# A change to a kernel

A Trainium2 kernel in Tile for eight cores. Each change is traced through the code before it is run; then its result is given, and at the end why.

## The inputs

From the reference program:

~~~python
kernel_name = 'mk_seq_preln_d1_jaxref_r4_a006e2'
~~~

The reference program's inputs, by name, type and shape, before any split over the cores:

~~~text
L0_attn_x: bfloat16 [2, 2048, 256]
L0_attn_wq: bfloat16 [256, 256]
L0_attn_bq: bfloat16 [256]
L0_attn_wk: bfloat16 [256, 256]
L0_attn_bk: bfloat16 [256]
L0_attn_wv: bfloat16 [256, 256]
L0_attn_bv: bfloat16 [256]
L0_attn_wo: bfloat16 [256, 256]
L0_attn_bo: bfloat16 [256]
L0_attn_w3d: bfloat16 [3, 256]
L0_attn_b3d: bfloat16 [3]
L0_ffn_gate_w: bfloat16 [8, 256]
L0_ffn_gate_bias: bfloat16 [8]
L0_ffn_w1: bfloat16 [8, 256, 256]
L0_ffn_w3: bfloat16 [8, 256, 256]
L0_ffn_w2: bfloat16 [8, 256, 256]
L0_ffn_sw1: bfloat16 [512, 256]
L0_ffn_sw3: bfloat16 [512, 256]
L0_ffn_sw2: bfloat16 [256, 512]
~~~

## The kernel

This version passes the check below.

~~~python
from concourse import mybir
import concourse.bass as bass
from concourse.replica_groups import PhysicalAddress, get_dma_mask_from_physical, logical_to_physical_core_id
BF = mybir.dt.bfloat16
F32 = mybir.dt.float32
ACT = mybir.ActivationFunctionType
OP = mybir.AluOpType
AX = mybir.AxisListType
GROUPS = [list(range(8))]
def input_shard_spec():
    return {"L0_attn_x": ("core_a", None, None)}
def kernel(tc, ins, outs):
    nc = tc.nc
    out = outs[0]
    ins = {k: v[tuple(slice(None) for _ in v.shape)] for k, v in ins.items()}
    x = ins["L0_attn_x"][0]
    EN = mybir.EngineType
    with (
        tc.sbuf_pool(name="const", bufs=1) as cp,
        tc.sbuf_pool(name="work", bufs=2) as wk,
        tc.psum_pool(name="pab", bufs=4) as pab,
        tc.psum_pool(name="pacc", bufs=2) as pacc,
        tc.psum_pool(name="pmisc", bufs=2) as pmisc,
        tc.manual_schedule(engines={EN.Activation, EN.DVE, EN.PE, EN.Pool}),
    ):
        def bank(name="bank", dt=F32, shape=None):
            return pab.tile(shape or [128, 512 if dt == F32 else 1024], dt, name=name, tag="bank")
        def acc(name="acc", shape=None):
            return pacc.tile(shape or [128, 512], F32, name=name, tag="acc")
        def misc(dt=F32, shape=None):
            return pmisc.tile(shape or [128, 512 if dt == F32 else 1024], dt, name="misc", tag="misc")
        xk = cp.tile([128, 16, 256], BF, name="xk")
        xv = x.rearrange("(t p) d -> p t d", p=128)
        def load_x(eng, g):
            eng.dma_start(out=xk[:, 4 * g:4 * g + 4, :], in_=xv[:, 4 * g:4 * g + 4, :])
        w3n = cp.tile([3, 256], BF, name="w3n")
        won = cp.tile([128, 2, 256], BF, name="won")
        wvn = cp.tile([128, 2, 256], BF, name="wvn")
        nc.scalar.dma_start(out=w3n[:], in_=ins["L0_attn_w3d"])
        load_x(nc.sync, 0)
        load_x(nc.sync, 1)
        load_x(nc.sync, 2)
        load_x(nc.sync, 3)
        nc.sync.dma_start(out=won[:], in_=ins["L0_attn_wo"].rearrange("(t p) d -> p t d", p=128))
        nc.sync.dma_start(out=wvn[:], in_=ins["L0_attn_wv"].rearrange("(t p) d -> p t d", p=128))
        bob = cp.tile([128, 256], BF, name="bob")
        nc.sync.dma_start(out=bob[:], in_=ins["L0_attn_bo"].partition_broadcast(128))
        bvc = cp.tile([128, 2, 1], BF, name="bvc")
        nc.sync.dma_start(out=bvc[:], in_=ins["L0_attn_bv"].rearrange("(t p o) -> p t o", p=128, o=1))
        gwn = cp.tile([8, 256], BF, name="gwn")
        nc.sync.dma_start(out=gwn[:], in_=ins["L0_ffn_gate_w"])
        gbb = cp.tile([128, 8], BF, name="gbb")
        nc.sync.dma_start(out=gbb[:], in_=ins["L0_ffn_gate_bias"].partition_broadcast(128))
        sw1T = cp.tile([128, 2, 512], BF, name="sw1T")
        sw3T = cp.tile([128, 2, 512], BF, name="sw3T")
        sw2T = cp.tile([128, 4, 256], BF, name="sw2T")
        nc.sync.dma_start_transpose(out=sw1T[:], in_=ins["L0_ffn_sw1"])
        nc.sync.dma_start_transpose(out=sw3T[:], in_=ins["L0_ffn_sw3"])
        nc.sync.dma_start_transpose(out=sw2T[:], in_=ins["L0_ffn_sw2"])
        wT = {}
        for k in ("w1", "w3", "w2"):
            wT[k] = [cp.tile([128, 2, 1024], BF, name=f"{k}T{i}") for i in range(2)]
        for i in range(2):
            for k in ("w1", "w3", "w2"):
                src = ins["L0_ffn_" + k].rearrange("e a b -> (e a) b")
                nc.sync.dma_start_transpose(out=wT[k][i][:], in_=src[i * 1024:(i + 1) * 1024, :])
        ident = cp.tile([128, 128], BF, name="ident")
        nc.gpsimd.memset(ident[:], 0.0)
        nc.gpsimd.affine_select(out=ident[:], in_=ident[:], compare_op=OP.not_equal, fill=1.0,
                                base=0, pattern=[[-1, 128]], channel_multiplier=1)
        eps = cp.tile([128, 1], F32, name="eps")
        nc.vector.memset(eps[:], 1e-5)
        dum = cp.tile([128, 1], F32, name="dum")
        nc.scalar.activation(dum[:], eps[:], ACT.Sqrt)
        ones = cp.tile([128, 1], BF, name="ones")
        nc.vector.memset(ones[:], 1.0)
        KR = cp.tile([128, 16, 18], BF, name="KR")
        QR = cp.tile([128, 16, 18], BF, name="QR")
        nc.vector.memset(KR[:, :, 15:18], 1.0)
        nc.vector.memset(QR[:, :, 12:15], 1.0)
        wp = cp.tile([128, 2, 7], BF, name="wp")
        nc.vector.memset(wp[:, :, 6:7], 1.0)
        mhalf = cp.tile([128, 2], F32, name="mhalf")
        nc.vector.memset(mhalf[:], -0.5)
        c_v = nc.vector.partition_id() % 4
        pid_g = nc.gpsimd.partition_id()
        xq = cp.tile([128, 4, 256], BF, name="xq")
        xqv = x.rearrange("(s r c) d -> r s c d", s=4, r=128, c=4)
        nc.gpsimd.dma_start(out=xq[:].unsqueeze(2), in_=xqv[:, :, bass.ds(pid_g % 4, 1), :])
        xT = cp.tile([128, 2, 2048], BF, name="xT")
        xn = cp.tile([128, 16, 256], BF, name="xn")
        ss = cp.tile([128, 16], F32, name="ss")
        KT = cp.tile([128, 2048], BF, name="KT")
        QT = cp.tile([128, 512], BF, name="QT")
        nc.vector.memset(KT[:], 0.0)
        nc.vector.memset(QT[:], 0.0)
        junk_a = cp.tile([128, 256], BF, name="junk_a")
        junk_v = cp.tile([128, 256], BF, name="junk_v")
        def ss_act(t):
            nc.scalar.activation(junk_a[:], xk[:, t, :], ACT.Square, accum_out=ss[:, t:t + 1])
        def ss_dve(t):
            nc.vector.tensor_tensor_reduce(out=junk_v[:], in0=xk[:, t, :], in1=xk[:, t, :], scale=1.0, scalar=0.0,
                                           op0=OP.mult, op1=OP.add, accum_out=ss[:, t:t + 1])
        def trans_x(g, h):
            px = bank("px", BF) if h else misc(BF)
            for t in range(4):
                nc.tensor.transpose(px[:, t * 128:t * 128 + 128], xk[:, 4 * g + t, h * 128:(h + 1) * 128], ident[:])
            (nc.vector.tensor_copy if h and g < 3 else nc.scalar.copy)(xT[:, h, g * 512:(g + 1) * 512], px[:, 0:512])
        pps = {}
        mr = {}
        def normalise_act(b, t0, t1):
            mean, rstd = mr[b]
            nb = wk.tile([128, 8], F32, name="nb")
            nc.vector.scalar_tensor_tensor(out=nb[:], in0=mean[:], scalar=-1.0, in1=rstd[:], op0=OP.mult, op1=OP.mult)
            for t in range(t0, t1):
                nc.scalar.activation(xn[:, 8 * b + t, :], xk[:, 8 * b + t, :], ACT.Identity, bias=nb[:, t:t + 1], scale=rstd[:, t:t + 1])
        def normalise(b, t0=0):
            mean, rstd = mr[b]
            for t in range(t0, 8):
                nc.vector.tensor_scalar(out=xn[:, 8 * b + t, :], in0=xk[:, 8 * b + t, :], scalar1=mean[:, t:t + 1],
                                        scalar2=rstd[:, t:t + 1], op0=OP.subtract, op1=OP.mult)
                yield
        def ss_pool(t0, n):
            sqp = cp.tile([128, n, 256], F32, name=f"sqp{t0}")
            nc.gpsimd.tensor_tensor(out=sqp[:], in0=xk[:, t0:t0 + n, :], in1=xk[:, t0:t0 + n, :], op=OP.mult)
            for w in (128, 64):
                nc.gpsimd.tensor_tensor(out=sqp[:, :, 0:w], in0=sqp[:, :, 0:w], in1=sqp[:, :, w:2 * w], op=OP.add)
            return lambda: nc.vector.reduce_sum(ss[:, t0:t0 + n], sqp[:, :, 0:64], axis=AX.X)
        def pos(g):
            b = g // 2
            if b not in pps:
                pps[b] = acc("ppos", [128, 8, 7])
            for t in range(4 * g, 4 * g + 4):
                for h in range(2):
                    nc.tensor.matmul(pps[b][:, t - 8 * b, :], lhsT=xT[:, h, t * 128:(t + 1) * 128],
                                     rhs=wp[:, h, :], start=h == 0, stop=h == 1)
        def chain(b):
            T = slice(8 * b, 8 * b + 8)
            pp = pps[b]
            def tl(nm, *sh):
                return wk.tile([128, 8, *sh], F32, name=nm)
            mean, m2, var, std, rstd = tl("mean"), tl("m2"), tl("var"), tl("std"), tl("rstd")
            nc.vector.tensor_scalar(out=mean[:], in0=pp[:, :, 6], scalar1=1.0 / 256, scalar2=None, op0=OP.mult)
            yield
            nc.vector.scalar_tensor_tensor(out=m2[:], in0=mean[:], scalar=256.0, in1=mean[:], op0=OP.mult, op1=OP.mult)
            yield
            nc.vector.tensor_tensor(out=var[:], in0=ss[:, T], in1=m2[:], op=OP.max)
            yield
            nc.vector.tensor_tensor(out=var[:], in0=var[:], in1=m2[:], op=OP.subtract)
            nc.scalar.activation(std[:], var[:], ACT.Sqrt, bias=eps[:], scale=1.0 / 256)
            yield
            yield
            nc.vector.reciprocal(rstd[:], std[:])
            mr[b] = (mean, rstd)
            yield
            P6 = tl("P6", 6)
            nc.vector.tensor_tensor(out=P6[:], in0=pp[:, :, 0:6], in1=rstd[:].unsqueeze(2).to_broadcast([128, 8, 6]), op=OP.mult)
            yield
            nc.vector.tensor_copy(KR[:, T, 0:6], P6[:])
            yield
            nc.vector.tensor_tensor(out=KR[:, T, 6:12], in0=P6[:], in1=KR[:, T, 0:6], op=OP.subtract)
            qv = QR[:, T, 0:12].rearrange("p t (a h i) -> p t a h i", a=2, h=2)
            for h in range(2):
                nc.vector.tensor_scalar(out=qv[:, :, :, h, :], in0=KR[:, T, 6 * h:6 * h + 6].rearrange("p t (a i) -> p t a i", a=2),
                                        scalar1=-2.0, scalar2=None, op0=OP.mult)
            yield
            pt, sq, nn, n2 = tl("pt", 3), tl("sq", 3), tl("nn"), tl("n2")
            nc.vector.tensor_tensor(out=pt[:], in0=KR[:, T, 0:3], in1=KR[:, T, 6:9], op=OP.add)
            yield
            nc.vector.scalar_tensor_tensor(out=sq[:], in0=pt[:], scalar=1.0 + 2.0 ** -19, in1=pt[:], op0=OP.mult, op1=OP.mult)
            yield
            nc.vector.reduce_sum(nn[:], sq[:], axis=AX.X)
            yield
            nc.vector.tensor_copy(KR[:, T, 12], nn[:])
            yield
            nc.vector.tensor_tensor(out=n2[:], in0=nn[:], in1=KR[:, T, 12], op=OP.subtract)
            yield
            nc.vector.tensor_copy(KR[:, T, 13], n2[:])
            yield
            nc.vector.tensor_tensor(out=KR[:, T, 14], in0=n2[:], in1=KR[:, T, 13], op=OP.subtract)
            yield
            nc.vector.tensor_copy(QR[:, T, 15:18], KR[:, T, 12:15])
            yield
        def trans_kq(b):
            pk = [bank("pk", BF) for _ in range(2)]
            for t in range(4):
                nc.tensor.transpose(pk[0][0:18, t * 128:(t + 1) * 128], KR[:, 8 * b + t, :], ident[:])
            if b == 0:
                nc.scalar.copy(KT[0:18, 0:512], pk[0][0:18, 0:512])
            pq = bank("pq")
            for t in range(8):
                nc.tensor.matmul(pq[0:18, t * 32:(t + 1) * 32], lhsT=QR[:, 8 * b + t, :], rhs=sel[:], start=True, stop=True)
            for t in range(4):
                nc.tensor.transpose(pk[1][0:18, t * 128:(t + 1) * 128], KR[:, 8 * b + 4 + t, :], ident[:])
            yield
            nc.vector.tensor_copy(QT[0:18, b * 256:(b + 1) * 256], pq[0:18, 0:256])
            yield
            if b:
                nc.vector.tensor_copy(KT[0:18, 1024:1536], pk[0][0:18, 0:512])
            nc.vector.tensor_copy(KT[0:18, b * 1024 + 512:b * 1024 + 1024], pk[1][0:18, 0:512])
            yield
        def cols(H, kt):
            full = 4 if H == 0 else 12
            if kt < full:
                return kt * 256, 256, H * 256
            return full * 256 + (kt - full) * 128, 128, H * 256 + 128
        NKT = (8, 16)
        NC = (1536, 3584)
        Dm = [cp.tile([128, NC[H]], F32, name=f"D{H}") for H in range(2)]
        Em = [cp.tile([128, NC[H]], BF, name=f"E{H}") for H in range(2)]
        def dist(H, banks=()):
            kt = 0
            banks = list(banks)
            while kt < NKT[H]:
                pg = banks.pop(0)() if banks else bank("pdist")
                o0, n, _ = cols(H, kt)
                for off in range(0, 512, n):
                    _, _, qo = cols(H, kt)
                    nc.tensor.matmul(pg[:, off:off + n], lhsT=KT[:, kt * 128:(kt + 1) * 128],
                                     rhs=QT[:, qo:qo + n], start=True, stop=True)
                    kt += 1
                nc.scalar.activation(Dm[H][:, o0:o0 + 512], pg[:], ACT.Sqrt)
                yield
        woT = cp.tile([128, 2, 256], BF, name="woT")
        gwT = cp.tile([128, 2, 8], BF, name="gwT")
        Wvo = cp.tile([128, 2, 256], BF, name="Wvo")
        bias = cp.tile([128, 256], F32, name="bias")
        xr = cp.tile([128, 4, 256], F32, name="xr")
        def weights_pe():
            pw2 = misc(BF)
            for h in range(2):
                for o in range(2):
                    nc.tensor.transpose(pw2[:, h * 256 + o * 128:h * 256 + (o + 1) * 128],
                                        won[:, o, h * 128:(h + 1) * 128], ident[:])
            for h in range(2):
                nc.tensor.transpose(pw2[:, 512 + h * 8:512 + h * 8 + 8], gwn[:, h * 128:(h + 1) * 128], ident[0:8, 0:8])
            yield
            nc.scalar.copy(woT[:].rearrange("p h o -> p (h o)"), pw2[:, 0:512])
            nc.scalar.copy(gwT[:].rearrange("p h e -> p (h e)"), pw2[:, 512:528])
            yield
        def weights_vo():
            pm = misc()
            for dh in range(2):
                for h in range(2):
                    nc.tensor.matmul(pm[:, dh * 256:(dh + 1) * 256], lhsT=wvn[:, h, dh * 128:(dh + 1) * 128],
                                     rhs=woT[:, h, :], start=h == 0, stop=h == 1)
            yield
            nc.vector.tensor_copy(Wvo[:].rearrange("p h o -> p (h o)"), pm[:])
            yield
        def weights_bias():
            pb = acc("pb")
            for h in range(2):
                nc.tensor.matmul(pb[:, 0:256], lhsT=bvc[:, h, :].to_broadcast([128, 128]), rhs=woT[:, h, :],
                                 start=h == 0, stop=h == 1)
            nc.vector.tensor_tensor(out=bias[:], in0=pb[:, 0:256], in1=bob[:], op=OP.add)
            for h in range(2):
                nc.gpsimd.tensor_tensor(out=xr[:, 2 * h:2 * h + 2, :], in0=xq[:, 2 * h:2 * h + 2, :],
                                        in1=bias[:].unsqueeze(1).to_broadcast([128, 2, 256]), op=OP.add)
        wsum = cp.tile([3, 1], F32, name="wsum")
        nc.vector.reduce_sum(wsum[:], w3n[:], axis=AX.X)
        wmean = cp.tile([3, 1], F32, name="wmean")
        nc.vector.tensor_scalar(out=wmean[:], in0=wsum[:], scalar1=1.0 / 256, scalar2=None, op0=OP.mult)
        w3c = cp.tile([3, 256], BF, name="w3c")
        nc.vector.tensor_scalar(out=w3c[:], in0=w3n[:], scalar1=wmean[:], scalar2=None, op0=OP.subtract)
        sel = cp.tile([128, 32], BF, name="sel")
        nc.vector.tensor_copy(sel[:].unsqueeze(2), ident[:].rearrange("p (r c) -> p r c", c=4)[:, :, bass.ds(c_v, 1)])
        ss_act(0)
        ss_act(1)
        fin6 = ss_pool(6, 2)
        ss_dve(2)
        trans_x(0, 0)
        pw = acc("pw", [128, 2, 4])
        for h in range(2):
            nc.tensor.matmul(pw[:, h, 0:3], lhsT=w3c[:, h * 128:(h + 1) * 128], rhs=ident[0:3, 0:3], start=True, stop=True)
        nc.vector.tensor_copy(wp[:, :, 0:3], pw[:, :, 0:3])
        nc.vector.tensor_copy(wp[:, :, 3:6], pw[:, :, 0:3])
        trans_x(0, 1)
        ss_act(4)
        ss_dve(3)
        trans_x(1, 0)
        trans_x(1, 1)
        ss_act(5)
        fin6()
        ss_fin = ss_pool(12, 4)
        stair = cp.tile([128, 904], BF, name="stair")
        nc.gpsimd.memset(stair[:], 1.0)
        nc.gpsimd.affine_select(out=stair[:], in_=stair[:], compare_op=OP.is_ge, fill=0.0,
                                base=-384, pattern=[[1, 904]], channel_multiplier=-1)
        tie = cp.tile([128, 8], F32, name="tie")
        nc.gpsimd.iota(tie[:], pattern=[[1, 8]], base=0, channel_multiplier=0, allow_small_or_imprecise_dtypes=True)
        mask = cp.tile([128, 4, 128], BF, name="mask")
        for j in range(4):
            nc.gpsimd.tensor_copy(
                mask[:, j, :].unsqueeze(2),
                stair[:, 384 - 128 * j:384 - 128 * j + 512].rearrange("p (r c) -> p r c", c=4)[:, :, bass.ds(pid_g % 4, 1)])
        res = [cp.tile([128, 2, 8, 256], BF, name=f"res{H}") for H in range(2)]
        for H in range(2):
            nc.gpsimd.memset(res[H][:, :, 1:8, :], 0.0)
        pos(0)
        trans_x(2, 0)
        pos(1)
        c0, c1 = chain(0), chain(1)
        for _ in range(4):
            next(c0)
        trans_x(2, 1)
        trans_x(3, 0)
        for _ in range(3):
            next(c0)
        trans_x(3, 1)
        next(c0)
        pos(2)
        pos(3)
        for t in range(8, 12):
            ss_act(t)
        next(c0)
        next(c0)
        for _ in range(2):
            next(c0)
        normalise_act(0, 0, 1)
        next(c1)
        next(c0)
        next(c1)
        for _ in c0:
            pass
        ss_fin()
        wpe, wvo = weights_pe(), weights_vo()
        next(wpe)
        kq0, kq1 = trans_kq(0), trans_kq(1)
        next(kq0)
        next(c1)
        next(kq0)
        next(c1)
        next(kq0)
        next(wpe)
        for _ in dist(0):
            pass
        next(wvo)
        n0 = normalise(0, 1)
        next(c1)
        next(c1)
        for _ in c1:
            next(n0, None)
        gbt = cp.tile([128, 8], F32, name="gbt")
        nc.vector.scalar_tensor_tensor(out=gbt[:], in0=tie[:], scalar=-1e-7, in1=gbb[:], op0=OP.mult, op1=OP.add)
        weights_bias()
        warm = bank("warm")
        for _ in range(4):
            nc.tensor.matmul(warm[:], lhsT=xT[:, 0, 0:128], rhs=xT[:, 0, 0:512], start=True, stop=True)
        next(kq1)
        for _ in n0:
            pass
        x2 = cp.tile([128, 4, 256], F32, name="x2")
        x2T = [cp.tile([128, 2, 256], BF, name=f"x2T{H}") for H in range(2)]
        gates = {}
        def exps(H):
            kt = 0
            while kt < NKT[H]:
                o0, n, _ = cols(H, kt)
                k = 2 if H and kt < 4 else 4
                o1 = o0 + k * n
                nc.scalar.activation(Em[H][:, o0:o1], Dm[H][:, o0:o1], ACT.Exp, scale=-0.25)
                kt += k
        def masks(H, slots=(0, 1)):
            for s in slots:
                o0, n, _ = cols(H, 4 * (2 * H + s))
                v = Em[H][:, o0:o0 + 4 * n].rearrange("p (k n) -> p k n", k=4)[:, :, 0:128]
                nc.vector.tensor_tensor(out=v, in0=v, in1=mask[:], op=OP.mult)
        def attend(H):
            pu = acc("pu")
            pd = misc(F32, [128, 2])
            last = NKT[H] - 1
            for kt in range(NKT[H]):
                o, n, qo = cols(H, kt)
                q0 = qo - H * 256
                for h in range(2):
                    nc.tensor.matmul(pu[:, h * 256 + q0:h * 256 + q0 + n], lhsT=xn[:, kt, h * 128:(h + 1) * 128],
                                     rhs=Em[H][:, o:o + n], start=kt == 0 and h == 0, stop=kt == last and h == 1)
                for s in range(q0 // 128, 2):
                    e0 = o + s * 128 - q0
                    nc.tensor.matmul(pd[:, s:s + 1], lhsT=Em[H][:, e0:e0 + 128], rhs=ones[:],
                                     start=kt == 0 and s == 0, stop=kt == last and s == 1)
                yield
            rden = wk.tile([128, 2], F32, name="rden")
            ub = [wk.tile([128, 2, 128], BF, name=f"ub{s}") for s in range(2)]
            for s in range(2):
                nc.vector.tensor_copy(ub[s][:], pu[:].rearrange("p (h s q) -> p h s q", h=2, s=2)[:, :, s, :])
            nc.vector.reciprocal(rden[:], pd[:])
            yield
            po = [misc(F32, [128, 256]) for _ in range(2)]
            for s in range(2):
                for h in range(2):
                    nc.tensor.matmul(po[s][:], lhsT=ub[s][:, h, :], rhs=Wvo[:, h, :], start=h == 0, stop=h == 1)
            yield
            st2 = wk.tile([128, 2, 6], F32, name="st2")
            mv = wk.tile([128, 2, 2], F32, name="mv")
            for s in range(2):
                nc.vector.scalar_tensor_tensor(out=x2[:, 2 * H + s, :], in0=po[s][:],
                                               scalar=rden[:, s:s + 1], in1=xr[:, 2 * H + s, :], op0=OP.mult, op1=OP.add)
                yield
            for s in range(2):
                nc.vector.bn_stats(out=st2[:, s, :], in_=x2[:, 2 * H + s, :])
                yield
            for s in range(2):
                nc.vector.bn_aggr(out=mv[:, s, :], in_=st2[:, s, :])
            yield
            r2 = wk.tile([128, 2], F32, name="r2")
            ve = wk.tile([128, 2], F32, name="ve")
            nc.vector.tensor_scalar(out=ve[:], in0=mv[:, :, 1], scalar1=1e-5, scalar2=None, op0=OP.add)
            nc.gpsimd.tensor_tensor(out=r2[:], in0=ve[:], in1=mhalf[:], op=OP.pow)
            yield
            x2n = wk.tile([128, 2, 256], BF, name="x2n")
            for s in range(2):
                nc.vector.tensor_scalar(out=x2n[:, s, :], in0=x2[:, 2 * H + s, :], scalar1=mv[:, s, 0:1],
                                        scalar2=r2[:, s:s + 1], op0=OP.subtract, op1=OP.mult)
                yield
            pt2 = misc(BF)
            for h in range(2):
                for s in range(2):
                    nc.tensor.transpose(pt2[:, h * 256 + s * 128:h * 256 + s * 128 + 128],
                                        x2n[:, s, h * 128:(h + 1) * 128], ident[:])
            (nc.scalar.copy if H else nc.vector.tensor_copy)(x2T[H][:].rearrange("p h q -> p (h q)"), pt2[:, 0:512])
            yield
            pl = misc(F32, [128, 2, 8])
            for s in range(2):
                for h in range(2):
                    nc.tensor.matmul(pl[:, s, :], lhsT=x2T[H][:, h, s * 128:(s + 1) * 128], rhs=gwT[:, h, :],
                                     start=h == 0, stop=h == 1)
            def t28(nm, dt=F32):
                return wk.tile([128, 2, 8], dt, name=nm)
            def bc(v):
                return v.unsqueeze(2).to_broadcast([128, 2, 8])
            yield
            mx = wk.tile([128, 2], F32, name="mx")
            nc.vector.reduce_max(mx[:], pl[:], axis=AX.X)
            yield
            lg, si, dd, ex, sc, sb, m8 = (t28(nm) for nm in ("lg", "si", "dd", "ex", "sc", "sb", "m8"))
            gt = t28("gt")
            nc.vector.scalar_tensor_tensor(out=lg[:], in0=pl[:], scalar=-1.0, in1=bc(mx[:]), op0=OP.add, op1=OP.subtract)
            nc.scalar.activation(si[:], lg[:], ACT.Silu)
            yield
            nc.vector.tensor_tensor(out=dd[:], in0=lg[:], in1=si[:], op=OP.subtract)
            yield
            nc.vector.reciprocal(dd[:], dd[:])
            yield
            nc.vector.tensor_tensor(out=ex[:], in0=si[:], in1=dd[:], op=OP.mult)
            yield
            sm = wk.tile([128, 2], F32, name="sm")
            rs = wk.tile([128, 2], F32, name="rs")
            nc.vector.reduce_sum(sm[:], ex[:], axis=AX.X)
            yield
            for s in range(2):
                nc.vector.scalar_tensor_tensor(out=sb[:, s, :], in0=gbt[:], scalar=sm[:, s:s + 1], in1=ex[:, s, :],
                                               op0=OP.mult, op1=OP.add)
            nc.vector.reciprocal(rs[:], sm[:])
            yield
            for s in range(2):
                nc.vector.max(out=m8[:, s, :], in_=sb[:, s, :])
            nc.vector.tensor_tensor(out=sc[:], in0=ex[:], in1=bc(rs[:]), op=OP.mult)
            yield
            for s in range(2):
                nc.vector.scalar_tensor_tensor(out=gt[:, s, :], in0=sb[:, s, :], scalar=m8[:, s, 1:2], in1=sc[:, s, :],
                                               op0=OP.is_ge, op1=OP.mult)
            gates[H] = gt
            yield
        ov = out.rearrange("b (s r c) d -> b s r (c d)", s=4, r=128, c=4)
        def store(H, s, engines):
            for b in range(2):
                engines[b].dma_start(out=ov[b, 2 * H + s],
                                     in_=res[H][:, s, 4 * b:4 * b + 4, :].rearrange("p c d -> p (c d)"))
        def send(cc, H, slots):
            for arm in tc.SwitchCoreId([EN.Pool], n=128):
                rank = arm.logical % 8
                root = arm.logical - rank
                phys = [logical_to_physical_core_id(root + r, arm.node_id_4) for r in range(8)]
                masks_ = [get_dma_mask_from_physical(phys[r], phys[0]) for r in range(8)]
                to = PhysicalAddress.from_phys(phys[0], node_id=arm.node_id_4)
                if not rank and H == 0:
                    cc.wait_entry_barrier(synchronizes=[])
                for s in slots:
                    if rank:
                        cc.remote_dma(res[H][:, s, rank, :], res[H][:, s, 0, :], remote_sem=cc.sems[2 * H + s],
                                      pid=to.pnc, routing_id=to.rid, dma_engine_mask=masks_[rank])
                    else:
                        cc.wait_inc(cc.sems[2 * H + s], sum(m.bit_count() for m in masks_[1:]), acquire=[res[H][:, s, 1:8, :]])
        def ffn(H, s0, ns, lag, pool, merge, order):
            py = {}
            hs, ab_ = {}, {}
            lead = order[0] == 0
            yd = cp.tile([128, ns, 256], F32, name=f"yd{H}{s0}")
            yp = cp.tile([128, ns, 256], F32, name=f"yp{H}{s0}")
            nq = 128 * ns
            Q = slice(s0 * 128, s0 * 128 + nq)
            xs = x2[:, 2 * H + s0:2 * H + s0 + ns, :]
            final = res[H][:, s0:s0 + ns, 0, :]
            def up(r):
                ab = [bank("pa"), bank("pb")]
                e = order[r]
                for which in range(2):
                    for it in range(2):
                        for kh in range(2):
                            if e < 0:
                                w = (sw1T, sw3T)[which][:, kh, (2 * (e + 2) + it) * 128:(2 * (e + 2) + it + 1) * 128]
                            else:
                                w = wT[("w1", "w3")[which]][e // 4][:, kh, (e % 4) * 256 + it * 128:(e % 4) * 256 + it * 128 + 128]
                            nc.tensor.matmul(ab[which][:, it * nq:(it + 1) * nq], lhsT=w, rhs=x2T[H][:, kh, Q],
                                             start=kh == 0, stop=kh == 1)
                ab_[r] = ab
            def act(r):
                ab = ab_.pop(r)
                n = 2 * nq
                s_ = wk.tile([128, 512], BF, name="sil", bufs=3)
                nc.scalar.activation(s_[:, 0:n], ab[0][:, 0:n], ACT.Silu)
                h_ = wk.tile([128, 512], BF, name="hh", bufs=4)
                hs[r] = h_
                nc.vector.tensor_tensor(out=h_[:, 0:n], in0=s_[:, 0:n], in1=ab[1][:, 0:n], op=OP.mult)
                yield
            def down(r):
                h_ = hs.pop(r)
                e = order[r]
                py[e] = py.pop(-2) if e == -1 else acc("py")
                for it in range(2):
                    for tt in range(ns):
                        if e < 0:
                            w = sw2T[:, 2 * (e + 2) + it, :]
                        else:
                            w = wT["w2"][e // 4][:, it, (e % 4) * 256:(e % 4 + 1) * 256]
                        nc.tensor.matmul(py[e][:, tt * 256:(tt + 1) * 256], lhsT=h_[:, it * nq + tt * 128:it * nq + tt * 128 + 128],
                                         rhs=w, start=e != -1 and it == 0 and tt == 0, stop=e != -2 and it == 1 and tt == ns - 1)
            def collect(r):
                e = order[r]
                if e == -2:
                    return
                p = py.pop(e)
                g = gates[H]
                if e == -1:
                    nc.vector.tensor_tensor(out=final if r == 9 else yd[:], in0=p[:, 0:256 * ns].rearrange("p (s d) -> p s d", s=ns),
                                            in1=yd[:] if r == 9 else xs, op=OP.add)
                elif e in pool:
                    z = yp if e == pool[0] and not lead else wk.tile([128, ns, 256], F32, name=f"z{ns}")
                    for tt in range(ns):
                        nc.scalar.activation(z[:, tt, :], p[:, tt * 256:(tt + 1) * 256], ACT.Copy, scale=g[:, s0 + tt, e:e + 1])
                    if lead or e != pool[0]:
                        nc.gpsimd.tensor_tensor(out=yp[:], in0=xs if e == pool[0] else yp[:], in1=z[:], op=OP.add)
                    if r == 9:
                        nc.gpsimd.tensor_tensor(out=final, in0=yd[:], in1=yp[:], op=OP.add)
                else:
                    for tt in range(ns):
                        nc.vector.scalar_tensor_tensor(out=final[:, tt, :] if r == 9 else yd[:, tt, :], in0=p[:, tt * 256:(tt + 1) * 256],
                                                       scalar=g[:, s0 + tt, e:e + 1], in1=yp[:, tt, :] if lead and e == len(pool) else yd[:, tt, :],
                                                       op0=OP.mult, op1=OP.add)
                if e == merge:
                    nc.vector.tensor_tensor(out=yd[:], in0=yd[:], in1=yp[:], op=OP.add)
            up(0)
            yield
            yield from act(0)
            for r in range(1, 10):
                up(r)
                yield
                if r >= lag:
                    down(r - lag)
                yield
                yield from act(r)
                if r >= lag:
                    collect(r - lag)
                yield
            for r in range(10 - lag, 10):
                down(r)
                yield
                collect(r)
                yield
        def go(g, n=1):
            for _ in range(n):
                next(g, None)
        exps(0)
        masks(0, (0,))
        aA, aB = attend(0), attend(1)
        go(aA, 2)
        next(kq1)
        masks(0, (1,))
        for _ in kq1:
            pass
        d1 = dist(1, [lambda: bank("pdist")] * 4 + [acc])
        n1 = normalise(1)
        fA = ffn(0, 0, 2, 2, (0, 2, 4, 5, 6, 7), None, (-2, -1, *range(8)))
        f2 = ffn(1, 0, 1, 2, (1, 3), 5, (-2, -1, *range(8)))
        f3 = ffn(1, 1, 1, 2, (0,), None, (*range(8), -2, -1))
        go(d1, 1)
        go(aA, 1)
        go(d1, 1)
        go(aA, 1)
        go(d1, 1)
        go(wvo)
        go(n1, 2)
        go(aA, 2)
        go(d1, 1)
        go(aA, 2)
        go(d1, 3)
        for _ in d1:
            raise AssertionError
        exps(1)
        go(n1, 2)
        go(aA)
        go(aA)
        warm = bank("warm")
        for _ in range(9):
            nc.tensor.matmul(warm[:], lhsT=xT[:, 0, 0:128], rhs=xT[:, 0, 0:512], start=True, stop=True)
        go(aA, 6)
        go(n1, 3)
        go(aB, 4)
        go(aA, 2)
        go(aA)
        masks(1, (0,))
        go(aB, 2)
        go(aA)
        go(fA)
        go(aB, 2)
        go(aA, 2)
        go(n1)
        masks(1, (1,))
        go(aB, 2)
        go(aA, 3)
        go(fA, 2)
        go(aA, 4)
        go(aB, 4)
        go(fA, 3)
        go(aB, 2)
        go(fA, 2)
        go(aB)
        go(fA, 2)
        go(fA, 2)
        go(aB)
        go(fA, 2)
        go(aB, 2)
        go(fA, 3)
        go(aB, 2)
        go(fA)
        go(aB, 2)
        go(fA, 4)
        go(fA, 3)
        go(aB, 2)
        go(fA)
        go(fA, 3)
        go(aB)
        go(fA)
        go(fA)
        go(aB, 3)
        go(fA, 2)
        go(aB, 2)
        go(fA)
        go(fA, 3)
        go(aB, 2)
        go(fA)
        go(f2)
        go(fA)
        go(f2)
        go(aB)
        go(f2)
        go(fA, 2)
        go(f2, 2)
        go(aB, 2)
        go(f2)
        go(f2, 4)
        go(fA)
        go(f2, 4)
        with tc.collective(replica_groups=GROUPS, shared_outs=[res[0][:], res[1][:]], sems=4) as cc:
            send(cc, 0, (0, 1))
            for s in range(2):
                store(0, s, (nc.sync, nc.sync))
            for _ in aB:
                raise AssertionError
            go(f2, 24)
            go(f3)
            go(f2)
            go(f3)
            go(f2)
            go(f3)
            go(f2)
            go(f3, 3)
            go(f2)
            send(cc, 1, (0,))
            store(1, 0, (nc.sync, nc.sync))
            for _ in f3:
                pass
            nc.sync.dma_start(out=ov[0, 3][:, 0:256], in_=res[1][:, 1, 0, :])
            send(cc, 1, (1,))
            nc.sync.dma_start(out=ov[1, 3], in_=res[1][:, 1, 4:8, :].rearrange("p c d -> p (c d)"))
            nc.scalar.dma_start(out=ov[0, 3][:, 256:1024], in_=res[1][:, 1, 1:4, :].rearrange("p c d -> p (c d)"))
~~~

## The check

Each version is built for the chip and then run in the instruction-level simulator with its race detector on. The run must end, and the outputs must be finite and agree with the reference within bounds. A version can fail by a data race, a semaphore race, a deadlock, NaN or inf, wrong values, a read of memory that it has not written, or a refusal by the build. The simulator fills memory that was never written with NaN and refuses most reads of bytes that still belong to an earlier tile. Tile gives a tile its slot at its first write; tiles of one tag take their slots in the order in which the code first writes them, while other ready work may be reordered; a deadlock over slots is found when the kernel is built.

## Change 1, to the kernel above

~~~diff
--- before.py
+++ after.py
@@ -80,6 +80,9 @@
         nc.vector.memset(QR[:, :, 12:15], 1.0)
         wp = cp.tile([128, 2, 7], BF, name="wp")
         nc.vector.memset(wp[:, :, 6:7], 1.0)
+        onef = cp.tile([128, 1], F32, name="onef")
+        nc.vector.memset(onef[:], 1.0)
+        esum = cp.tile([128, 256], F32, name="esum")
         mhalf = cp.tile([128, 2], F32, name="mhalf")
         nc.vector.memset(mhalf[:], -0.5)
         c_v = nc.vector.partition_id() % 4
@@ -367,7 +370,7 @@
                 nc.vector.tensor_tensor(out=v, in0=v, in1=mask[:], op=OP.mult)
         def attend(H):
             pu = acc("pu")
-            pd = misc(F32, [128, 2])
+            pd = None if H else misc(F32, [128, 2])
             last = NKT[H] - 1
             for kt in range(NKT[H]):
                 o, n, qo = cols(H, kt)
@@ -375,7 +378,12 @@
                 for h in range(2):
                     nc.tensor.matmul(pu[:, h * 256 + q0:h * 256 + q0 + n], lhsT=xn[:, kt, h * 128:(h + 1) * 128],
                                      rhs=Em[H][:, o:o + n], start=kt == 0 and h == 0, stop=kt == last and h == 1)
-                for s in range(q0 // 128, 2):
+                if H:
+                    if kt == 1:
+                        nc.gpsimd.tensor_tensor(out=esum[:], in0=Em[H][:, 0:256], in1=Em[H][:, 256:512], op=OP.add)
+                    elif kt > 1:
+                        nc.gpsimd.tensor_tensor(out=esum[:, q0:256], in0=esum[:, q0:256], in1=Em[H][:, o:o + n], op=OP.add)
+                for s in range(q0 // 128, 0 if H else 2):
                     e0 = o + s * 128 - q0
                     nc.tensor.matmul(pd[:, s:s + 1], lhsT=Em[H][:, e0:e0 + 128], rhs=ones[:],
                                      start=kt == 0 and s == 0, stop=kt == last and s == 1)
@@ -384,17 +392,27 @@
             ub = [wk.tile([128, 2, 128], BF, name=f"ub{s}") for s in range(2)]
             for s in range(2):
                 nc.vector.tensor_copy(ub[s][:], pu[:].rearrange("p (h s q) -> p h s q", h=2, s=2)[:, :, s, :])
-            nc.vector.reciprocal(rden[:], pd[:])
-            yield
-            po = [misc(F32, [128, 256]) for _ in range(2)]
+            if not H:
+                nc.vector.reciprocal(rden[:], pd[:])
+            yield
+            if H:
+                both = misc()
+                po = [both[:, 0:256], both[:, 256:512]]
+            else:
+                po = [misc(F32, [128, 256])[:] for _ in range(2)]
             for s in range(2):
                 for h in range(2):
-                    nc.tensor.matmul(po[s][:], lhsT=ub[s][:, h, :], rhs=Wvo[:, h, :], start=h == 0, stop=h == 1)
-            yield
+                    nc.tensor.matmul(po[s], lhsT=ub[s][:, h, :], rhs=Wvo[:, h, :], start=h == 0, stop=h == 1)
+            yield
+            if H:
+                pd = misc(F32, [128, 2])
+                for s in range(2):
+                    nc.tensor.matmul(pd[:, s:s + 1], lhsT=esum[:, s * 128:(s + 1) * 128], rhs=onef[:], start=s == 0, stop=s == 1)
+                nc.vector.reciprocal(rden[:], pd[:])
             st2 = wk.tile([128, 2, 6], F32, name="st2")
             mv = wk.tile([128, 2, 2], F32, name="mv")
             for s in range(2):
-                nc.vector.scalar_tensor_tensor(out=x2[:, 2 * H + s, :], in0=po[s][:],
+                nc.vector.scalar_tensor_tensor(out=x2[:, 2 * H + s, :], in0=po[s],
                                                scalar=rden[:, s:s + 1], in1=xr[:, 2 * H + s, :], op0=OP.mult, op1=OP.add)
                 yield
             for s in range(2):
~~~

### Trace

1. Hunks in order.
   - Hunk 1 adds `onef` [128,1] F32, set to 1.0 on the vector queue, and `esum` [128,256] F32, both in `const`.
   - Hunk 2 makes `pd` None for H=1, so `attend(1)` takes no `misc` slot at its start.
   - Hunk 3 adds Pool additions of `Em[1]` into `esum` at each kt ≥ 1, and empties the per-kt `pd` loop for H=1.
   - Hunk 4 restricts the early `reciprocal` to H=0. For H=1 it puts both `po` halves in one bank `both`, and after the next yield takes a fresh `pd`, runs two fp32 matmuls from `esum` and `onef`, and takes the reciprocal.
   - The reader `in0=po[s]` loses its `[:]`.

2. Indices of the sum. For H=1 `full` is 12. kt=0: o=0, n=256, qo=256, q0=0. kt=1: o=256, and the new line reads columns 0:256 and 256:512, which are kt 0 and 1. kt=2: `esum[:, 0:256]` plus `Em[1][:, 512:768]`. kt=11: o=2816, still 256 wide. kt=12: o=3072, n=128, qo=384, q0=128, so `esum[:, 128:256]` meets `Em[1][:, 3072:3200]`, 128 against 128. kt=15: o=3456, end 3584, the width of `Em[1]`. Every shape matches. The old loop summed s=0 over kt 0..11 and s=1 over kt 0..15, which is the same set.

3. Is each block of `Em[1]` final when Pool reads it? `exps(1)` is issued before the first `go(aB, 4)`, which takes kt 0..3. `masks(1, (0,))` covers kt 8..11 and comes before kt 4,5. `masks(1, (1,))` covers kt 12..15 and comes before kt 8,9. So each mask precedes the read of its block in the code, and Tile's tracked accesses make the Pool read wait on the vector write. The vector masks wait at most on Pool reads issued earlier. No value is read unmasked.

4. Is the in-place chain on Pool safe, given that its eight cores are not ordered with one another? The Trainium skill's GPSIMD engine page states the danger for a read of partitions that a different core wrote. Here operands and output all start at partition 0 and keep the same partition, so each core rereads only its own 16. Tile also tracks the dependency. The first write of `esum` at kt=1 covers all 256 columns, so nothing unwritten is read.

5. Operand legality on Pool. bf16 + bf16 into F32 and F32 + bf16 into F32, all in SBUF, no PSUM operand. Elementwise work is computed in fp32, and accumulation is held in F32, so low precision is not introduced.

6. The new matmuls. `lhsT=esum[:, s*128:(s+1)*128]` is [128,128] F32, `rhs=onef` is [128,1] F32, out `pd[:, s:s+1]` is [128,1] F32 in PSUM. Both operands share one dtype, and a matmul in fp32 loads its own weights. Out is lhsT.T @ rhs, hence the partition sum for each query: the old denominator. The skill does not give a separate width rule for fp32 with one moving column.

7. Flags of that pair: s=0 has `start=True`, s=1 has `start=False`. The PSUM page says the start clears bits over the whole bank for the quadrants written, all four here, so column 1 has a clear bit and is overwritten. If an fp32 matmul runs as several passes, the later passes accumulate on bits set by the first, still right.

8. `both` in one bank: could the start at s=1 destroy the finished `po[0]`? The order is s=0 h=0, s=0 h=1, s=1 h=0, s=1 h=1. The second start clears bits, not data, and no matmul returns to columns 0:256. So the sums stand. The bank is 512 fp32, 2 KiB exactly.

9. Could the vector engine read `po[0]` while TensorE writes `po[1]` in that bank? All four matmuls are issued before the first `scalar_tensor_tensor`, and Tile serializes two engines on one bank of a tensor. The read waits for them. `pd` lies in another slot, hence another bank; its reciprocal follows its two matmuls in the code.

10. Slots of `misc`, two of them. Trips of aB: 4+2+2+2+4+2 = 16 for kt, 17 the copies, 18 `both`, 19 `pd`, reciprocal and x2 for s=0, 20 x2 for s=1. At trip 18 the earlier holders are the `pt2` and `pl` of aA; `pl` is last read at `lg`, reached in `go(aA, 2)` before aB's kt 8. Both slots are therefore free. `both` takes one and `pd` the other. `pt2` comes at trip 26, after both were read in code order. `ffn` uses only `bank` and `acc`. The dropped early `pd` even frees a slot during aA's tail. No cycle forms.

11. Trip counts: every yield of `attend` is kept, so `for _ in aB: raise AssertionError` still finds it exhausted. `rden` of H=1 is first written at trip 19, after aA's; its readers follow, with two buffers on the tag.

12. Does an added wait close a loop? Pool waits on scalar and vector results issued earlier, TensorE waits on `esum` issued earlier, the vector reciprocal waits on TensorE. Each edge points back in the code, and each of those queues keeps code order. `send` is issued after aB's end, so the collective arms do not stand in front of the additions.

13. Precision and space. `Em` is bf16 in both forms and the sum is fp32 in both; only the order of additions changes, so the gates move by rounding alone. Growth is about 1 KiB per partition, while the listed tiles come to well under 180 KiB of about 208, so space is not in question.

14. Weighing: no fault was followed to a failure. The riskiest access is the fp32 matmul over `esum` into a late `pd`, since it is the only fp32 matmul here; matching dtypes and `start=s == 0` close it. The second risk, `both` shared by two groups, closes on their running one after the other on disjoint columns. The forecast is that the version passes.

Verdict before the run: it passes the check (chance of passing: 88 in 100).

### Result

The version passed the check.

## Why change 1 passed

A near version deadlocked:

~~~text
concourse.bass_interp.DeadlockException: Deadlock detected!
Tile misc_591 (needed by I-761, InstMatmult from kernel.py::405) is waiting for a slot of tag 'misc' (without tag= or offset=, a tile's tag is its name) of pool 'pmisc' (bufs=2); all of that tag's slots are held by misc_750, misc_751.
If the tiles on a line above must be live at the same time, raise bufs= for their tag or give some of them another tag.
Core 0, ins I-762, InstMatmult from kernel.py::405 deadlocked waiting for instruction I-761, InstMatmult from kernel.py::405 to start in instruction I-762
[cut]
~~~

From that version to this one:

~~~diff
--- before.py
+++ after.py
@@ -371,5 +371,5 @@
         def attend(H):
             pu = acc("pu")
-            pd = misc(F32, [128, 2])
+            pd = None if H else misc(F32, [128, 2])
             last = NKT[H] - 1
             for kt in range(NKT[H]):
@@ -396,10 +396,15 @@
                 nc.vector.reciprocal(rden[:], pd[:])
             yield
-            po = [misc(F32, [128, 256]) for _ in range(2)]
+            if H:
+                both = misc()
+                po = [both[:, 0:256], both[:, 256:512]]
+            else:
+                po = [misc(F32, [128, 256])[:] for _ in range(2)]
             for s in range(2):
                 for h in range(2):
-                    nc.tensor.matmul(po[s][:], lhsT=ub[s][:, h, :], rhs=Wvo[:, h, :], start=h == 0, stop=h == 1)
+                    nc.tensor.matmul(po[s], lhsT=ub[s][:, h, :], rhs=Wvo[:, h, :], start=h == 0, stop=h == 1)
             yield
             if H:
+                pd = misc(F32, [128, 2])
                 for s in range(2):
                     nc.tensor.matmul(pd[:, s:s + 1], lhsT=esum[:, s * 128:(s + 1) * 128], rhs=onef[:], start=s == 0, stop=s == 1)
@@ -408,5 +413,5 @@
             mv = wk.tile([128, 2, 2], F32, name="mv")
             for s in range(2):
-                nc.vector.scalar_tensor_tensor(out=x2[:, 2 * H + s, :], in0=po[s][:],
+                nc.vector.scalar_tensor_tensor(out=x2[:, 2 * H + s, :], in0=po[s],
                                                scalar=rden[:, s:s + 1], in1=xr[:, 2 * H + s, :], op0=OP.mult, op1=OP.add)
                 yield
~~~

The easiest break is in `misc`, which has two slots. For H=1 the `po` values stay live until `scalar_tensor_tensor` reads them. That instruction also needs `rden`, which comes from `pd`, and for H=1 `pd` is first written after `po`, so `po` and `pd` must hold slots together.

In this version `both = misc()` puts both `po` halves in one [128,512] F32 bank, and the late `pd` takes the other slot. By then aA has read `pt2` and `pl` for the last time (`lg`, its trip 22, before aB's kt 8), so both slots can be had.

The near version made two tiles with `po = [misc(F32, [128, 256]) for _ in range(2)]` and wrote `pd` only afterwards. The message gives bufs=2, all slots held by misc_750 and misc_751, and misc_591 waiting at a matmul. By the second hunk's header, line 405 of the near version is the `pd` matmul, so misc_591 is `pd`, whose `misc` call stood at the start of `attend`; the two holders are the `po` tiles, the last of the tag to be written before it. The `po` tiles could not be released without `rden`, and `pd` could not be written without a slot.

The deciding rule is stated under the check: a slot is taken at the first write, and the message confirms the count. Moving the `pd` call does not by itself shorten its hold; merging `po` saves the slot. Sharing the bank is sound because the groups run one after the other on disjoint columns: by the PSUM page, a start clears bits, not data.

The trace in hindsight. The forecast was right. Step 10 decided it by counting `misc` holders at the `po` and `pd` trips: one slot for `both`, one for `pd`. Steps 8 and 9 closed the shared bank.

Step 10 is false in "`pt2` comes at trip 26": sixteen kt trips, 17 copies, 18 `po`, 19 and 20 x2, 21 and 22 `bn_stats`, 23 `bn_aggr`, 24 `r2`, 25 and 26 `x2n`, so `pt2` comes at trip 27. Its conclusion stands.

Step 7's account of several fp32 passes was a guess. The pass settles in the simulator that this fp32 pair builds and gives values within bounds; how the chip runs it is not run.

To carry over. When a change moves a reduction's matmul behind other tiles of the same PSUM tag, count the tiles that must be live together at its first write, including those whose last reader needs its result, against `bufs`.
